# A change to a kernel

A Trainium2 kernel in raw Bass. Each change is traced through the code before it is run; then its result is given, and at the end why.

## The inputs

From the reference program:

~~~python
kernel_name = 'mk_gnn_ffn_d2_gnn_r32_59a282'
~~~

The reference program's inputs, by name, type and shape:

~~~text
x: float32 [3125, 256]
src: int32 [53125]
dst: int32 [53125]
L0_gnn_Wq: float32 [256, 256]
L0_gnn_bq: float32 [256]
L0_gnn_Wk: float32 [256, 256]
L0_gnn_bk: float32 [256]
L0_gnn_Wv: float32 [256, 256]
L0_gnn_bv: float32 [256]
L0_ffn_W_fx: float32 [256, 512]
L0_ffn_b_fx: float32 [512]
L0_ffn_W_x: float32 [256, 512]
L0_ffn_b_x: float32 [512]
L0_ffn_W_slice: float32 [64, 64]
L0_ffn_b_slice: float32 [64]
L0_ffn_W_q: float32 [64, 64]
L0_ffn_W_k: float32 [64, 64]
L0_ffn_W_v: float32 [64, 64]
L0_ffn_W_out: float32 [512, 256]
L0_ffn_b_out: float32 [256]
L0_ffn_temperature: float32 [1, 8, 1, 1]
L1_gnn_Wq: float32 [2, 256, 256]
L1_gnn_Wk: float32 [2, 256, 256]
L1_gnn_Wv: float32 [2, 256, 256]
L1_gnn_Wo: float32 [2, 256, 256]
L1_gnn_ln_g: float32 [2, 256]
L1_gnn_ln_b: float32 [2, 256]
L1_gnn_w1: float32 [256, 1024]
L1_gnn_b1: float32 [1024]
L1_gnn_w2: float32 [1024, 256]
L1_gnn_b2: float32 [256]
L1_ffn_W_gat: float32 [256, 16]
L1_ffn_att_src: float32 [4, 4]
L1_ffn_att_dst: float32 [4, 4]
L1_ffn_b_gat: float32 [16]
L1_ffn_ln_gamma: float32 [16]
L1_ffn_ln_beta: float32 [16]
L1_ffn_W1: float32 [4, 256, 512]
L1_ffn_b1: float32 [4, 512]
L1_ffn_W2: float32 [4, 512, 256]
L1_ffn_b2: float32 [4, 256]
L1_ffn_edge_index: int32 [2, 32768]
~~~

## The kernel

This version passes the check below. Parts that the changes do not touch are left out, as marked.

~~~python
from contextlib import ExitStack
import numpy as np
import concourse.bass as bass
from concourse import mybir
F32 = mybir.dt.float32
F16 = mybir.dt.float16
I32 = mybir.dt.int32
ALU = mybir.AluOpType
ACT = mybir.ActivationFunctionType
AX = mybir.AxisListType
N = 3125
P = 125
T = N // P
D = 256
KD = D // 128
G = 5
GT = T // G
GN = GT * P
SPLIT = ((0, 3 * P), (3 * P, GN))
NN = N * N
CELLS = 128 * N * T
LOWER = 1024.0
# ... lines 23 to 31 stand in the diff
    with nc.Block() as block:
        @block.sync
        def _(sp):
            for ph in phases:
                if "sync" in ph:
                    ph["sync"](sp)
        @block.scalar
        def _(act):
# ... lines 40 to 58 left out
def wait_from(eng, sem, value):
    if not (isinstance(value, int) and value <= 0):
        eng.wait_ge(sem, value)
# ... lines 62 to 65 left out
def wait_apart(eng, sem, value, passed):
    eng.wait_ge(sem, value)
    eng.sem_inc(passed, 1)
class Chip:
    def __init__(self, nc, ctx):
        self.nc, self.ctx, self.sems = nc, ctx, []
    def sem(self, name):
        self.sems.append(self.nc.alloc_semaphore(name))
        return self.sems[-1]
# ... lines 75 to 78 left out
def sb(nc, ctx, name, shape, dt=F32):
    return ctx.enter_context(nc.sbuf_tensor(name, shape, dt))
def ps(nc, ctx, name, shape):
    return ctx.enter_context(nc.psum_tensor(name, shape, F32))
def rows(ap, n):
    return ap.rearrange("(o n) -> o n", o=1).to_broadcast([n, ap.shape[0]])
def setup_phase(c, ident, ones, fold):
    zeroed, made = c.sem("zeroed"), c.sem("made")
    def gpsimd(pool):
        pool.memset(ident[:, :], 0.0).then_inc(zeroed, 1)
        pool.memset(fold[:, :], 0.0).then_inc(zeroed, 1)
        pool.memset(ones[:, :], 1.0).then_inc(zeroed, 1)
        pool.wait_ge(zeroed, 3)
        pool.affine_select(out=ident[:, :], in_=ident[:, :], compare_op=ALU.not_equal, fill=1.0, base=0,
                           pattern=[[-1, 128]], channel_multiplier=1).then_inc(made, 1)
        for q in range(4):
            pool.wait_ge(made, q + 1)
            pool.affine_select(out=fold[:, :], in_=fold[:, :], compare_op=ALU.not_equal, fill=1.0,
                               base=-32 * q, pattern=[[-1, 32]], channel_multiplier=1).then_inc(made, 1)
    return dict(gpsimd=gpsimd)
COLS = 6
def clear_phase(c, mats, zero, ident, diag_of):
    zset, looped = c.sem("zset"), c.sem("looped")
    cleared = [c.sem(f"cleared{i}") for i in range(len(mats))]
    def vector(dve):
        dve.memset(zero[:, :], 0.0).then_inc(zset, 1)
    def sync(sp):
        sp.wait_ge(zset, 1)
        for i, m in enumerate(mats):
# ... lines 108 to 110 left out
            if m is diag_of:
                sp.wait_ge(cleared[i], 16 * T)
                w = m[0:NN, :].rearrange("(r n) o -> r (n o)", n=N)
                for t in range(T):
                    sp.dma_start(w[t * P:(t + 1) * P, t * P:(t + 1) * P], ident[0:P, 0:P]).then_inc(looped, 16)
        sp.wait_ge(looped, 16 * T)
    return dict(vector=vector, sync=sync), cleared
# ... lines 118 to 136 left out
    def gpsimd(pool):
        pool.iota(spare[:, :], pattern=[[0, 1]], base=NN, channel_multiplier=1,
                  allow_small_or_imprecise_dtypes=True).then_inc(spared, 1)
        pool.memset(weight[:, :], 1.0).then_inc(spared, 1)
        pool.wait_ge(spared, 2)
        pool.affine_select(out=weight[:, :], in_=weight[:, :], compare_op=ALU.is_ge, fill=1.0 + LOWER, base=0,
                           pattern=[[1, lanes]], channel_multiplier=-1).then_inc(weighed, 1)
# ... lines 144 to 184 left out
    return dict(sync=sync, gpsimd=gpsimd, vector=vector, tensor=tensor), chosen
# ... lines 186 to 192 left out
    def gpsimd(pool):
        for clear in cleared:
            pool.wait_ge(clear, 16 * T)
        def turn(i):
            for u in range(COLS):
                if chosen is not None and u == 0:
                    pool.wait_ge(chosen, 3 * i + 3)
                pool.tensor_copy(slot_idx[:, u:u + 1], idx_all[0:lanes, bass.ds(i * COLS + u, 1)]).then_inc(staged, 1)
                pool.tensor_copy(slot_val[:, u:u + 1], val_all[0:lanes, bass.ds(i * COLS + u, 1)]).then_inc(staged, 1)
                wait_from(pool, landed[u % M], 16 * (COLS // M * i + u // M))
                wait_apart(pool, staged, 2 * COLS * i + 2 * (u + 1), passed)
                pool.indirect_dma_start(mats[u % M], bass.IndirectOffsetOnAxis(ap=slot_idx[:, u:u + 1], axis=0),
                                        slot_val[:, u:u + 1], None, compute_op=ALU.add).then_inc(landed[u % M], 16)
        peeled(pool, turns, turn)
        for m in range(M):
            pool.wait_ge(landed[m], 16 * turns * COLS // M)
    return dict(gpsimd=gpsimd)
# ... lines 210 to 231 left out
    def gpsimd(pool):
        if M == 2:
            for t in range(T):
                b = t % 2
                pool.wait_ge(loaded[b], 32 * (t // 2 + 1))
                pool.tensor_tensor(cnt[:, b, 0, :], cnt[:, b, 0, :], cnt[:, b, 1, :], ALU.add).then_inc(summed, 1)
# ... lines 238 to 258 left out
    return dict(sync=sync, gpsimd=gpsimd, vector=vector, scalar=scalar)
def norm_phase(nc, c, ctx, tag, x, h, scratch, gamma=None, beta=None):
    st = sb(nc, ctx, f"stats{tag}", [P, 3, T])
    gb = sb(nc, ctx, f"gb{tag}", [P, 2, D]) if gamma is not None else None
    done, sq, root, gin = (c.sem(f"{v}{tag}") for v in ("ln", "ln_sq", "ln_root", "ln_gb"))
# ... lines 264 to 297 left out
    return dict(sync=sync, vector=vector, scalar=scalar)
def transpose_group(pe, hs, bank, ident, ready, free, turned):
    for k in range(KD):
        for s, (lo, hi) in enumerate(SPLIT):
# ... lines 302 to 305 left out
def project_phase(nc, c, ctx, tag, h, w_dst, w_src, w_val, biases, scale, feat, v, ident, bank):
# ... lines 307 to 312 left out
    part = sb(nc, ctx, f"part{tag}", [128, 4, 2, GN], F16)
    (win, staged, turned, ht_ok, q_mm, v_mm, q_full, q_high, q_low, v_out, kept, bcol_ok) = (
        c.sem(f"{x}{tag}") for x in ("p_w", "p_stage", "p_turn", "p_ht", "p_q", "p_v", "p_full", "p_high", "p_low",
# ... lines 316 to 318 left out
    def sync(sp):
# ... lines 320 to 326 left out
        def group(g):
            for q in range(4):
                sp.wait_ge(q_low, 4 * g + q + 1)
                sp.wait_ge(q_high, 4 * g + q + 1)
                for hl in range(2):
                    sp.dma_start(feat[q // 2][hl][(q % 2) * 128:(q % 2 + 1) * 128, bass.ds(g * GN, GN)],
                                 part[:, q, hl, :]).then_inc(kept, 16)
        peeled(sp, G, group)
        sp.wait_ge(kept, 16 * 8 * G)
    def gpsimd(pool):
        def group(g):
            wait_from(pool, turned, 4 * g)
            for j in range(GT):
                pool.tensor_copy(hs[:, j, :], h[:, bass.ds(g * GT + j, 1), :].rearrange("p o n -> p (o n)")).then_inc(staged, 1)
        peeled(pool, G, group)
# ... lines 342 to 367 left out
    def scalar(act):
        if biases:
            act.wait_ge(win, 16 * nw)
            act.mul(bcol[:, 0, :], bcol[:, 0, :], scale).then_inc(bcol_ok, 1)
            act.wait_ge(bcol_ok, 1)
        def group(g):
            wait_from(act, v_mm, GT * g)
            for k in range(KD):
                for s, (lo, hi) in enumerate(SPLIT):
                    act.wait_ge(turned, 4 * g + 2 * k + s + 1)
                    act.copy(ht[:, k, lo:hi], bank[2 * k + s][:, 0:hi - lo]).then_inc(ht_ok, 1)
            for q in range(4):
                for s, (lo, hi) in enumerate(SPLIT):
# ... lines 381 to 383 left out
                    src = bank[4 + 2 * (q % 2) + s][:, 0:hi - lo]
                    sc = scale if q < 2 else 1.0
                    act.activation(full[:, q % 2, lo:hi], src, ACT.Identity, scale=sc,
                                   bias=bcol[:, q // 2, q % 2:q % 2 + 1] if biases else 0.0).then_inc(q_full, 1)
        peeled(act, G, group)
    def vector(dve):
        if biases:
            dve.wait_ge(win, 16 * nw)
        def group(g):
            for q in range(4):
# ... lines 394 to 396 left out
                dve.tensor_copy(part[:, q, 0, :], full[:, q % 2, :]).then_inc(q_high, 1)
                dve.wait_ge(q_high, 4 * g + q + 1)
                dve.tensor_tensor(part[:, q, 1, :], full[:, q % 2, :], part[:, q, 0, :], ALU.subtract).then_inc(q_low, 1)
            for j in range(GT):
                dve.wait_ge(v_mm, GT * g + j + 1)
                out = v[0:P, bass.ds(g * GT + j, 1), :].rearrange("p o n -> p (o n)")
                if biases:
                    dve.tensor_tensor(out, bank[vbank[j]][0:P, 0:D], brow[:, :], ALU.add).then_inc(v_out, 1)
                else:
# ... lines 406 to 416 stand in the diff
    PT = sb(nc, ctx, f"PT{tag}", [P, 3, 4 * P])
# ... lines 418 to 433 stand in the diff
        fd = [f.rearrange("(h d) n -> d h n", d=32) for f in feat[0]]
        fs = [f.rearrange("(h d) n -> d h n", d=32) for f in feat[1]]
# ... lines 436 to 451 stand in the diff
            sp.dma_start(wo[:, :, :], w_out.rearrange("(k p) n -> p k n", p=128)).then_inc(a_in, 16)
        if dot:
            for r in range(4):
# ... lines 455 to 717 stand in the diff
        pool.tensor_copy(hs[:, j, :], h[:, bass.ds(g * GT + j, 1), :].rearrange("p o n -> p (o n)")).then_inc(staged, 1)
def turned_out(act, g, ht, bank, turned, ht_ok):
    for k in range(KD):
        for s, (lo, hi) in enumerate(SPLIT):
            act.wait_ge(turned, 4 * g + 2 * k + s + 1)
            act.copy(ht[:, k, lo:hi], bank[2 * k + s][:, 0:hi - lo]).then_inc(ht_ok, 1)
def ffn_phase(nc, c, ctx, tag, h, x, w1, b1, w2, b2, func, experts, hidden, gate, ident, bank):
    E, M = experts, hidden // 128
    w1s = sb(nc, ctx, f"w1{tag}", [128, KD, E, hidden])
# ... lines 727 to 733 left out
    (win, staged, turned, ht_ok, up_mm, up_out, down_mm, down_b, down_out) = (
        c.sem(f"{v}{tag}") for v in ("f_w", "f_stage", "f_turn", "f_ht", "f_up", "f_mid", "f_down", "f_plus", "f_x"))
# ... lines 736 to 743 left out
    def gpsimd(pool):
        def group(g):
            stage_rows(pool, g, h, hs, turned, staged)
        peeled(pool, G, group)
# ... lines 748 to 778 left out
    def scalar(act):
        act.wait_ge(win, 64 * E)
        def group(g):
            wait_from(act, up_mm, U * E * g)
            turned_out(act, g, ht, bank, turned, ht_ok)
            for e in range(E):
                wait_from(act, down_mm, GT * (E * g + e))
                for m in range(M):
                    for s, (lo, hi) in enumerate(SPLIT):
                        act.wait_ge(up_mm, U * (E * g + e) + 2 * m + s + 1)
                        act.activation(mid[:, m, lo:hi], bank[(2 * m + s) % 4][:, 0:hi - lo], func,
                                       bias=b1s[:, e, m:m + 1]).then_inc(up_out, 1)
        peeled(act, G, group)
    def vector(dve):
        dve.wait_ge(win, 64 * E)
        def group(g):
            for e in range(E):
                for j in range(GT):
                    i = e * GT + j
                    n = E * GT * g + i
                    row = x[0:P, bass.ds(g * GT + j, 1), :].rearrange("p o n -> p (o n)")
                    dve.wait_ge(down_mm, n + 1)
                    dve.tensor_tensor(plus[:, i % 2, :], bank[4 + i % 4][0:P, 0:D], b2s[:, e, :], ALU.add).then_inc(down_b, 1)
                    dve.wait_ge(down_b, n + 1)
                    if gate is None:
                        dve.tensor_tensor(row, row, plus[:, i % 2, :], ALU.add).then_inc(down_out, 1)
# ... lines 805 to 811 left out
    return dict(sync=sync, gpsimd=gpsimd, tensor=tensor, scalar=scalar, vector=vector)
SH, SG = 8, 64
SI = SH * SG
SM = SI // 128
def slice_phase(nc, c, ctx, tag, h, a, swt, token, norm, ident, ones, bank):
# ... lines 817 to 846 left out
    def gpsimd(pool):
        pool.memset(wsl[:, :], 0.0).then_inc(wz, 1)
        def group(g):
            stage_rows(pool, g, h, hs, turned, staged)
        peeled(pool, G, group)
# ... lines 852 to 902 left out
    def scalar(act):
        act.wait_ge(win, 16 * 15)
        def group(g):
# ... lines 906 to 908 left out
            for m in range(SM):
                for s, (lo, hi) in enumerate(SPLIT):
                    n = 2 * m + s
                    act.wait_ge(xm_mm, 8 * g + n + 1)
                    act.activation(xm[:, m, lo:hi], bank[n % 4][:, 0:hi - lo], ACT.Identity,
                                   bias=bx[:, m:m + 1]).then_inc(xm_out, 1)
# ... lines 915 to 925 left out
    def vector(dve):
        def heads(ap):
# ... lines 928 to 972 left out
    return dict(sync=sync, gpsimd=gpsimd, tensor=tensor, scalar=scalar, vector=vector)
def token_phase(nc, c, ctx, a, token, norm, mix, ident, bank):
    block = sb(nc, ctx, "block", [128, SM, 128])
    w3 = sb(nc, ctx, "w3", [128, 3, 128])
    wo = sb(nc, ctx, "wo_s", [128, SM, D])
# ... lines 978 to 993 left out
    def gpsimd(pool):
        pool.memset(w3[:, :, :], 0.0).then_inc(wz, 1)
        pool.memset(block[:, :, :], 0.0).then_inc(wz, 1)
# ... lines 997 to 1005 left out
        for lo, hi in halves:
# ... lines 1007 to 1019 left out
        for lo, hi in halves:
# ... lines 1021 to 1029 left out
        for lo, hi in halves:
# ... lines 1031 to 1066 left out
    return dict(sync=sync, gpsimd=gpsimd, tensor=tensor, scalar=scalar, vector=vector)
def spread_phase(nc, c, ctx, a, swt, mix, x, bank):
    part = sb(nc, ctx, "part_s", [128, SM, GN])
# ... lines 1070 to 1074 left out
    def gpsimd(pool):
        def group(g):
            wait_from(pool, mm_ok, GT * g)
            for m in range(SM):
                pool.tensor_copy(part[:, m, :], swt[:, m, bass.ds(g * GN, GN)]).then_inc(staged, 1)
        peeled(pool, G, group)
# ... lines 1081 to 1089 left out
    def vector(dve):
        dve.wait_ge(win, 16)
        def group(g):
            for j in range(GT):
                n = GT * g + j
                row = x[0:P, bass.ds(n, 1), :].rearrange("p o n -> p (o n)")
# ... lines 1096 to 1101 left out
    return dict(sync=sync, gpsimd=gpsimd, tensor=tensor, vector=vector)
RH, RE = 4, 4
RF = RH * RE
def router_phase(nc, c, ctx, h, a, vpad, nas, nad, nad5, ident, bank):
# ... lines 1106 to 1120 left out
    def gpsimd(pool):
        pool.wait_ge(prep, 1)
        for hd in range(RH):
            pool.affine_select(out=spread[:, hd, :], in_=spread[:, hd, :], compare_op=ALU.is_ge, fill=0.0,
                               base=-RE * hd, pattern=[[0, 128]], channel_multiplier=1).then_inc(masked, 1)
            pool.wait_ge(masked, 2 * hd + 1)
            pool.affine_select(out=spread[:, hd, :], in_=spread[:, hd, :], compare_op=ALU.is_ge, fill=0.0,
                               base=RE * hd + RE - 1, pattern=[[0, 128]], channel_multiplier=-1).then_inc(masked, 1)
        def group(g):
            stage_rows(pool, g, h, hs, turned, staged)
        peeled(pool, G, group)
# ... lines 1132 to 1157 left out
    def scalar(act):
        def group(g):
# ... lines 1160 to 1165 left out
            for hd in range(RH):
                for s, (lo, hi) in enumerate(SPLIT):
                    n = 2 * hd + s
                    act.wait_ge(row_mm, 2 * RH * g + n + 1)
                    act.copy(nas[:, hd, bass.ds(g * GN + lo, hi - lo)], bank[n % 4][:, 0:hi - lo]).then_inc(row_out, 1)
        peeled(act, G, group)
    def vector(dve):
        dve.wait_ge(win, 48)
        dve.tensor_scalar(spread[:, :, :].rearrange("p h n -> p (h n)"), asrc[:, 0:1].to_broadcast([RF, RH * 128]), -1.0,
                          None, ALU.mult).then_inc(prep, 1)
# ... lines 1176 to 1185 left out
        for hd in range(RH):
            dve.tensor_tensor(p3[:, :, hd, :], vpad[:, :, hd, 0:RE],
                              adst[:, hd * RE:(hd + 1) * RE].unsqueeze(1).to_broadcast([P, T, RE]), ALU.mult).then_inc(fin, 1)
        dve.wait_ge(fin, 1 + RH)
        dve.tensor_reduce(nad[:, :], prod[:, :].rearrange("p (n e) -> p n e", e=RE), AX.X, ALU.add, negate=True).then_inc(fin, 1)
        dve.wait_ge(fin, 2 + RH)
        dve.tensor_scalar(nad5[:, :], nad[:, :], 0.2, None, ALU.mult).then_inc(fin, 1)
    return dict(sync=sync, gpsimd=gpsimd, tensor=tensor, scalar=scalar, vector=vector)
def gate_phase(nc, c, ctx, a, agg, gate):
# ... lines 1195 to 1200 left out
    more = sb(nc, ctx, "more_g", [P, T])
    win, step, act_ok = c.sem("g_win"), c.sem("g_step"), c.sem("g_act")
# ... lines 1203 to 1205 left out
    def vector(dve):
# ... lines 1207 to 1211 left out
        def row(i):
# ... lines 1213 to 1231 left out
        for e in range(RE):
            first = True
            for j in range(RE):
# ... lines 1235 to 1237 left out
                if first:
                    then(dve.tensor_tensor(rank[:, :, e], s[:, :, j], s[:, :, e], op))
                    first = False
# ... lines 1241 to 1248 left out
        then(dve.tensor_reduce(st[:, 0, :], ex[:, :, :], AX.X, ALU.add))
        then(dve.reciprocal(st[:, 1, :], st[:, 0, :]))
        then(dve.tensor_tensor(gate[:, :].rearrange("p (t e) -> p t e", t=T), ex[:, :, :], col(1, RE), ALU.mult))
    def scalar(act):
        act.wait_ge(step, 7)
        act.activation(st[:, 2, :], st[:, 1, :], ACT.Sqrt).then_inc(act_ok, 1)
        act.wait_ge(step, 13 + RE * (1 + 2 * (RE - 2)) + 3)
        act.activation(ex[:, :, :], s[:, :, :], ACT.Exp).then_inc(act_ok, 1)
    return dict(sync=sync, vector=vector, scalar=scalar)
def program(nc, a, out, stop=99):
# ... lines 1259 to 1267 stand in the diff
        X = sb(nc, ctx, "X", [P, T, D])
        col1, col2 = len_cols(a["src"], P), len_cols2(a["L1_ffn_edge_index"], 128)
        wide1, wide2 = -(-col1 // COLS) * COLS, -(-col2 // COLS) * COLS
        idx1 = sb(nc, ctx, "idx1", [P, wide1], I32)
        val1 = sb(nc, ctx, "val1", [P, wide1])
        idx2 = sb(nc, ctx, "idx2", [128, wide2], I32)
        val2 = sb(nc, ctx, "val2", [128, wide2])
        mats = [nc.dram_tensor(f"count{i}", [CELLS, 1], F32, kind="Internal").ap() for i in range(3)]
        feat = [[nc.dram_tensor(f"feat{s}{p}", [D, N], F16, kind="Internal").ap() for p in range(2)] for s in range(2)]
        x_in = c.sem("x_in")
        def load_x(sp):
            sp.dma_start(X[:, :, :], a["x"].rearrange("(t p) d -> p t d", p=P)).then_inc(x_in, 16)
            sp.wait_ge(x_in, 16)
        run_block(nc, c, setup_phase(c, ident, ones, fold), dict(sync=load_x))
        if stop <= 0:
            return store(nc, c, X, out)
        with ExitStack() as g:
            zero = sb(nc, g, "zero", [128, N])
            clear, cleared = clear_phase(c, mats, zero, ident, mats[2])
            with ExitStack() as e:
# ... lines 1288 to 1291 left out
                run_block(nc, c, dict(sync=e1["sync"]), dict(sync=e2["sync"]), clear,
                          dict(gpsimd=e1["gpsimd"]), dict(gpsimd=e2["gpsimd"]),
                          dict(tensor=e1["tensor"], vector=e1["vector"]),
                          dict(tensor=e2["tensor"], vector=e2["vector"]), sc1)
        with ExitStack() as e:
            run_block(nc, c, bias_phase(nc, c, e, "_m", mats[0:2], mats[0]))
        def graph_layer(tag, H, w, biases, scale, resid, w_out, add_eps, side=None):
            with ExitStack() as g:
                V = sb(nc, g, f"values_{tag}", [P, T, D])
                with ExitStack() as e:
                    if H is None:
                        H = sb(nc, e, f"H{tag}", [P, T, D])
                        run_block(nc, c, norm_phase(nc, c, e, tag, resid, H, V))
# ... lines 1305 to 1311 stand in the diff
                    (a["L0_gnn_bk"], a["L0_gnn_bq"], a["L0_gnn_bv"]), -32 ** -0.5, X, None, None,
                    lambda e: [scatter_phase(nc, c, e, "_g", mats[2:3], 128, col2, idx2, val2, (), None)])
        if stop <= 3:
            return store(nc, c, X, out)
        with ExitStack() as g:
            swt = sb(nc, g, "swt", [128, SM, N])
            mix = sb(nc, g, "mix", [128, SM, D])
# ... lines 1319 to 1349 left out
        with ExitStack() as g:
            gate = sb(nc, g, "gate", [P, T * RE])
            agg = sb(nc, g, "agg_r", [P, T, RF])
            with ExitStack() as e:
                run_block(nc, c, bias_phase(nc, c, e, "_g", mats[2:3], mats[2]))
            with ExitStack() as e:
                vpad = sb(nc, e, "vpad", [P, T, RH, 32])
                nas = sb(nc, e, "nas", [128, RH, N])
                nad = sb(nc, e, "nad", [P, T * RH])
                nad5 = sb(nc, e, "nad5", [P, T * RH])
                with ExitStack() as f:
                    H = sb(nc, f, "H2", [P, T, D])
                    with ExitStack() as f2:
                        run_block(nc, c, norm_phase(nc, c, f2, "r", X, H, sb(nc, f2, "scr_r", [P, T, D])))
                    run_block(nc, c, router_phase(nc, c, f, H, a, vpad, nas, nad, nad5, ident, bank))
# ... lines 1365 to 1371 stand in the diff
                H = sb(nc, e, "H3", [P, T, D])
                with ExitStack() as f:
                    run_block(nc, c, norm_phase(nc, c, f, "x", X, H, sb(nc, f, "scr_x", [P, T, D])))
                run_block(nc, c, ffn_phase(nc, c, e, "_x", H, X, a["L1_ffn_W1"], a["L1_ffn_b1"], a["L1_ffn_W2"],
                                        a["L1_ffn_b2"], ACT.Gelu, RE, 512, gate, ident, bank))
        store(nc, c, X, out)
def len_cols(v, lanes):
# ... lines 1379 to 1381 left out
def store(nc, c, X, out):
    done = c.sem("done")
    def sync(sp):
        sp.dma_start(out.rearrange("(t p) d -> p t d", p=P), X[:, :, :]).then_inc(done, 16)
        sp.wait_ge(done, 16)
    run_block(nc, c, dict(sync=sync))
# ... lines 1388 to 1402 left out
~~~

## The check

Each version is built for the chip and then run in the instruction-level simulator with its race detector on. The run must end, and the outputs must be finite and agree with the reference within bounds. A version can fail by a data race, a semaphore race, a deadlock, NaN or inf, wrong values, a read of memory that it has not written, or a refusal by the build. The simulator fills memory that was never written with NaN and refuses most reads of bytes that still belong to an earlier tile.

## Change 1, to the kernel above

~~~diff
--- before.py
+++ after.py
@@ -23,9 +23,13 @@
 FAR = 1e30
 EMPTY = 1e20
 LN_EPS = 1e-5
-CHUNKS = ((0, 1000), (1000, 2000), (2000, 3000), (3000, N))
 GROUPS = tuple(tuple(range(4 * j, min(4 * j + 4, T))) for j in range(7))
+GROUP_COLS = tuple((4 * P * j, min(4 * P * (j + 1), N)) for j in range(7))
 LAST = len(GROUPS) - 1
+BIAS_COLS = ((0, 1000), (1000, 2000), (2000, 3000), (3000, N))
+EXP_COLS = ((0, 1000), (1000, 2000), (2000, N))
+EXP_NEED = {0: 0, 2: 1, 4: 2}
+EXP_AT = (0, 2, 4)
 ON_ACT = (0, 2, 4, 5, 6)
 ON_DVE = (1, 3)
 def run_block(nc, c, *phases):
@@ -406,11 +410,13 @@
                     dve.tensor_copy(out, bank[vbank[j]][0:P, 0:D]).then_inc(v_out, 1)
         peeled(dve, G, group)
     return dict(sync=sync, gpsimd=gpsimd, tensor=tensor, scalar=scalar, vector=vector)
-def attention_phase(nc, c, ctx, tag, heads, width, feat, gat, bias, v, resid, w_out, add_eps, ident, fold, bank, pairs):
+def attention_phase(nc, c, ctx, tag, heads, width, feat, gat, bias, v, resid, w_out, add_eps, ident, fold, bank):
     H = heads
     dot = feat is not None
-    NC = len(CHUNKS) if dot else 1
-    s_bank, t_bank, o_bank = bank[0:4], bank[4:6], bank[6:8]
+    pieces = GROUP_COLS if dot else EXP_COLS
+    NC = len(pieces)
+    NE = len(EXP_COLS)
+    s_bank, t_bank, o_bank = bank[0:3], bank[3:6], bank[6:8]
     slots = 4
     S = sb(nc, ctx, f"S{tag}", [P, slots, N])
     B = sb(nc, ctx, f"B{tag}", [P, N])
@@ -418,16 +424,20 @@
     PTL = sb(nc, ctx, f"PTL{tag}", [P, 2, P])
     O4 = sb(nc, ctx, f"O4{tag}", [128, 2, P])
     low = sb(nc, ctx, f"low{tag}", [P, H, NC])
-    z = sb(nc, ctx, f"z{tag}", [P, H])
-    rz = sb(nc, ctx, f"rz{tag}", [P, 2, H])
+    least = sb(nc, ctx, f"least{tag}", [P, H])
+    z = sb(nc, ctx, f"z{tag}", [P, H, NE])
+    rz = sb(nc, ctx, f"rz{tag}", [P, 3, H])
     agg = sb(nc, ctx, f"agg{tag}", [P, H * width])
-    names = ("a_in", "a_dA", "a_dB", "a_qk", "a_min", "a_exp", "a_turn", "a_evA", "a_evD", "a_pv", "a_o", "a_fold",
-             "a_small", "a_fin", "a_aggT", "a_aggC", "a_wo", "a_res", "a_t", "a_passed")
-    (a_in, d_a, d_b, s_qk, s_min, s_exp, s_turn, s_evA, s_evD, s_pv, s_o, s_fold, s_small, s_fin, s_aggT, s_aggC,
-     s_wo, s_res, s_t, s_passed) = (c.sem(f"{x}{tag}") for x in names)
-    b_in = [c.sem(f"a_b{i}{tag}") for i in range(len(CHUNKS))]
+    names = ("a_in", "a_dA", "a_dB", "a_qk", "a_red", "a_least", "a_exp", "a_turn", "a_evA", "a_evD", "a_pv", "a_o",
+             "a_fold", "a_small", "a_fin", "a_aggT", "a_aggC", "a_wo", "a_res", "a_fifth", "a_sum", "a_row", "a_passed", "a_passed2")
+    (a_in, d_a, d_b, s_qk, s_red, s_least, s_exp, s_turn, s_evA, s_evD, s_pv, s_o,
+     s_fold, s_small, s_fin, s_aggT, s_aggC, s_wo, s_res, s_fifth, s_sum, s_row, s_passed, s_went) = (
+        c.sem(f"{x}{tag}") for x in names)
+    b_in = [c.sem(f"a_b{i}{tag}") for i in range(len(BIAS_COLS))]
     biasv = bias[0:NN, :].rearrange("(t p n) o -> t p (n o)", p=P, n=N)
     HH = H // 2
+    b_free = (2, 4, 6, 7) if dot else (1, 2, 3, 3)
+    b_need = {0: (0,), 2: (1,), 4: (2,), 6: (3,)} if dot else {0: (0,), 1: (1,), 2: (2, 3)}
     if dot:
         A = sb(nc, ctx, f"A{tag}", [128, H, N], F16)
         Dt = sb(nc, ctx, f"Dt{tag}", [128, H, P], F16)
@@ -436,16 +446,21 @@
     else:
         nas, nad5, nad = gat
         T5 = sb(nc, ctx, f"T5{tag}", [P, 2, N])
+        row5 = sb(nc, ctx, f"row5{tag}", [P, H])
     if w_out is not None:
         wo = sb(nc, ctx, f"wo{tag}", [128, KD, D])
         aggT = sb(nc, ctx, f"aggT{tag}", [128, KD, P])
+    def before(t, h, n=1):
+        return (t, h - n) if h >= n else (t - 1, h - n + H)
+    def behind(t, h, n):
+        return (t, h + n) if h + n < H else (t + 1, h + n - H)
     def dst_half(sp, t, half):
         for r in range(4):
             with nc.allow_non_contiguous_dma(reason="125 float16 of a row"):
                 sp.dma_start(Dt[32 * r:32 * r + 32, half * HH:(half + 1) * HH, :],
                              fd[r // 2][:, half * HH:(half + 1) * HH, bass.ds(t * P, P)]).then_inc((d_a, d_b)[half], 16)
-    def bias_chunk(sp, t, i):
-        lo, hi = CHUNKS[i]
+    def bias_part(sp, t, i):
+        lo, hi = BIAS_COLS[i]
         sp.dma_start(B[:, lo:hi], biasv[t][:, lo:hi]).then_inc(b_in[i], 16)
     def sync(sp):
         if w_out is not None:
@@ -455,263 +470,282 @@
                 sp.dma_start(A[32 * r:32 * r + 32, :, :], fs[r % 2]).then_inc(a_in, 16)
             for half in range(2):
                 dst_half(sp, 0, half)
-        for i in range(len(CHUNKS)):
-            bias_chunk(sp, 0, i)
+        for i in range(len(BIAS_COLS)):
+            bias_part(sp, 0, i)
         with sp.Fori(0, T - 1) as t:
             if dot:
                 for half in range(2):
                     sp.wait_ge(s_qk, NC * (H * t + (half + 1) * HH))
                     dst_half(sp, t + 1, half)
-            for i in range(len(CHUNKS)):
-                sp.wait_ge(s_min, NC * (H * t + H - 1) + min(i, NC - 1) + 1)
-                bias_chunk(sp, t + 1, i)
+            for i in range(len(BIAS_COLS)):
+                sp.wait_ge(s_red, NC * (H * t + H - 1) + b_free[i])
+                bias_part(sp, t + 1, i)
     def tensor(pe):
-        pe.wait_ge(a_in, 16 * ((4 if dot else 0) + (w_out is not None))) if dot or w_out is not None else None
-        def scores(t, h, i, skip):
+        if dot or w_out is not None:
+            pe.wait_ge(a_in, 16 * ((4 if dot else 0) + (w_out is not None)))
+        def scores(t, h, j, first=False):
             if not dot:
                 return
             k = H * t + h
-            if i == 0 and h == 0:
+            if j == 0 and h == 0:
                 pe.wait_ge(d_a, 64 * (t + 1))
-            if i == 0 and h == HH:
+            if j == 0 and h == HH:
                 pe.wait_ge(d_b, 64 * (t + 1))
-            if not skip:
-                pe.wait_ge(s_min, NC * k + i - 1)
-            lo, hi = CHUNKS[i]
-            for b, x in enumerate(range(lo, hi, 500)):
-                n = min(500, hi - x)
-                mm = pe.matmul(s_bank[2 * (i % 2) + b][0:P, 0:n], Dt[:, h, :], A[:, h, x:x + n], start=True, stop=True)
-            mm.then_inc(s_qk, 1)
+            if j >= 3:
+                pe.wait_ge(s_red, NC * k + j - 2)
+            elif not first:
+                pe.wait_ge(s_red, NC * (k - 1) + (LAST, 4, 5)[j] + 1)
+            lo, hi = GROUP_COLS[j]
+            pe.matmul(s_bank[j % 3][0:P, 0:hi - lo], Dt[:, h, :], A[:, h, lo:hi], start=True,
+                      stop=True).then_inc(s_qk, 1)
+        def copied(t, h, j):
+            k = H * t + h
+            if j in ON_ACT:
+                pe.wait_ge(s_evA, len(ON_ACT) * k + ON_ACT.index(j) + 1)
+            else:
+                pe.wait_ge(s_evD, len(ON_DVE) * k + ON_DVE.index(j) + 1)
         def turn(t, h, j, first):
             k = H * t + h
-            if j == 0:
-                pe.wait_ge(s_exp, k + 1)
-            if j < 2:
-                if not first:
-                    pe.wait_ge(s_evA, 5 * (k - 1) + ON_ACT.index(5 + j) + 1)
-            elif j - 2 in ON_ACT:
-                pe.wait_ge(s_evA, 5 * k + ON_ACT.index(j - 2) + 1)
-            else:
-                pe.wait_ge(s_evD, 2 * k + ON_DVE.index(j - 2) + 1)
+            if j in EXP_NEED:
+                pe.wait_ge(s_exp, NE * k + EXP_NEED[j] + 1)
+            if j >= 3:
+                copied(t, h, j - 3)
+            elif not first:
+                copied(*before(t, h), (LAST, 4, 5)[j])
             for i, s in enumerate(GROUPS[j]):
-                mm = pe.transpose(t_bank[(h + j) % 2][0:P, i * P:(i + 1) * P], S[0:P, h % slots, s * P:(s + 1) * P], ident[0:P, 0:P])
+                mm = pe.transpose(t_bank[j % 3][0:P, i * P:(i + 1) * P], S[0:P, h % slots, s * P:(s + 1) * P],
+                                  ident[0:P, 0:P])
             mm.then_inc(s_turn, 1)
         def weigh(t, h, j, first):
             k = H * t + h
             if j == 0 and not (first and h < 2):
                 pe.wait_ge(s_fin, k - 1)
-            if j in ON_ACT:
-                pe.wait_ge(s_evA, 5 * k + ON_ACT.index(j) + 1)
-            else:
-                pe.wait_ge(s_evD, 2 * k + ON_DVE.index(j) + 1)
+            copied(t, h, j)
             for i, s in enumerate(GROUPS[j]):
                 w = PT[0:P, j % 3, i * P:(i + 1) * P] if j < LAST else PTL[0:P, h % 2, :]
-                mm = pe.matmul(o_bank[h % 2][32 * i:32 * i + 32, 0:P],
-                               v[0:P, s, 32 * h:32 * h + 32], w, start=(j == 0),
-                               stop=(j == LAST if i == 0 else j == LAST - 1))
+                mm = pe.matmul(o_bank[h % 2][32 * i:32 * i + 32, 0:P], v[0:P, s, 32 * h:32 * h + 32], w,
+                               start=(j == 0), stop=(j == LAST if i == 0 else j == LAST - 1))
             mm.then_inc(s_pv, 1)
         def fold_head(t, h):
             k = H * t + h
             pe.wait_ge(s_o, k + 1)
             pe.matmul(o_bank[h % 2][0:P, 128:160], O4[:, h % 2, :], fold[:, :], start=True,
                       stop=True).then_inc(s_fold, 1)
-        def out_project(t):
-            if w_out is None:
-                return
+        def turn_agg(t):
             pe.wait_ge(s_fin, H * (t + 1))
             for k in range(KD):
                 mm = pe.transpose(t_bank[1][:, k * P:(k + 1) * P], agg[0:P, k * 128:(k + 1) * 128], ident[0:P, 0:P])
             mm.then_inc(s_aggT, 1)
+        def out_project(t):
             pe.wait_ge(s_aggC, t + 1)
             for k in range(KD):
-                mm = pe.matmul(t_bank[0][0:P, 0:D], aggT[:, k, :], wo[:, k, :], start=(k == 0), stop=(k == KD - 1))
+                mm = pe.matmul(t_bank[2][0:P, 0:D], aggT[:, k, :], wo[:, k, :], start=(k == 0), stop=(k == KD - 1))
             mm.then_inc(s_wo, 1)
         def tile(t, first=False, last=False):
             for h in range(H):
-                ahead = not (last and h >= H - 2)
-                t2, h2 = (t, h + 2) if h + 2 < H else (t + 1, h + 2 - H)
                 for j in range(LAST + 1):
-                    if j == 4 and h == 1 and not first and w_out is not None:
-                        pe.wait_ge(s_evA, 5 * (H * t + h) + ON_ACT.index(2) + 1)
-                        pe.wait_ge(s_evD, 2 * (H * t + h) + ON_DVE.index(3) + 1)
-                        out_project(t - 1)
+                    if w_out is not None and not first and h == 2 and j == 2:
                         pe.wait_ge(s_res, t)
                     turn(t, h, j, first and h == 0)
-                    if j == 1 and not (first and h == 0):
-                        fold_head(*((t, h - 1) if h else (t - 1, H - 1)))
-                    if j < len(CHUNKS) and ahead:
-                        scores(t2, h2, j, False)
-                    if j >= 1:
-                        weigh(t, h, j - 1, first)
-                weigh(t, h, LAST, first)
+                    if not (last and h >= H - 2):
+                        scores(*behind(t, h, 2), j)
+                    if j >= 2:
+                        weigh(t, h, j - 2, first)
+                    elif not (first and h == 0):
+                        weigh(*before(t, h), LAST - 1 + j, first)
+                    if j == 3 and not (first and h == 0):
+                        fold_head(*before(t, h))
+                    if w_out is not None and not first:
+                        if h == 1 and j == LAST:
+                            copied(t, h, 4)
+                            turn_agg(t - 1)
+                        if h == 2 and j == 0:
+                            copied(t, 1, 5)
+                            out_project(t - 1)
         for h in range(2):
-            for i in range(NC if dot else 0):
-                scores(0, h, i, h == 0 and i < 2)
+            for j in range(LAST + 1):
+                scores(0, h, j, h == 0)
         tile(0, first=True)
         with pe.Fori(1, T - 1) as t:
             tile(t)
         tile(T - 1, last=True)
+        for j in (LAST - 1, LAST):
+            weigh(T - 1, H - 1, j, False)
         fold_head(T - 1, H - 1)
-        out_project(T - 1)
+        if w_out is not None:
+            turn_agg(T - 1)
+            out_project(T - 1)
     def vector(dve):
-        def lowest(t, h, first):
+        def reduce_piece(t, h, i):
             k = H * t + h
-            if not first:
+            lo, hi = pieces[i]
+            if i == 0 and not (isinstance(t, int) and k < slots):
                 dve.wait_ge(s_turn, 7 * (k - slots + 1))
-            if not dot:
-                lowest_gat(t, h, first)
-                return
-            for i, (lo, hi) in enumerate(CHUNKS):
-                if h == 0:
-                    dve.wait_ge(b_in[i], 16 * (t + 1))
-                if i:
-                    dve.wait_ge(s_min, NC * k + i)
+            if h == 0:
+                for b in b_need.get(i, ()):
+                    dve.wait_ge(b_in[b], 16 * (t + 1))
+            if dot:
                 wait_apart(dve, s_qk, NC * k + i + 1, s_passed)
-                w = hi - lo
-                sc = slice(0, w) if w <= 500 else slice(0, 500)
-                if w > 500:
-                    src = pairs[i % 2][0:P, :, 0:500]
-                    out = S[:, h % slots, lo:hi].rearrange("p (b n) -> p b n", n=500)
-                    b = B[:, lo:hi].rearrange("p (b n) -> p b n", n=500)
-                else:
-                    src, out, b = pairs[i % 2][0:P, 0, sc], S[:, h % slots, lo:hi], B[:, lo:hi]
-                dve.tensor_tensor_reduce(out, src, b, 1.0, EMPTY if i == 0 else low[:, h, i - 1:i], ALU.add, ALU.min,
-                                         low[:, h, i:i + 1]).then_inc(s_min, 1)
-        def lowest_gat(t, h, first):
+                src = s_bank[i % 3][0:P, 0:hi - lo]
+            else:
+                if i == 0:
+                    dve.wait_ge(s_fifth, k + 1)
+                src = T5[:, h % 2, lo:hi]
+                dve.scalar_tensor_tensor(out=src, in0=nas[0:P, h, lo:hi], scalar=nad[0:P, bass.ds(t * H + h, 1)],
+                                         in1=src, op0=ALU.add, op1=ALU.min).then_inc(s_row, 1)
+                wait_apart(dve, s_row, NC * k + i + 1, s_passed)
+            dve.tensor_tensor_reduce(S[:, h % slots, lo:hi], src, B[:, lo:hi], 1.0, EMPTY, ALU.add, ALU.min,
+                                     low[:, h, i:i + 1]).then_inc(s_red, 1)
+        def reduce_all(t, h):
             k = H * t + h
-            if h == 0:
-                for i in range(len(CHUNKS)):
-                    dve.wait_ge(b_in[i], 16 * (t + 1))
-            dve.wait_ge(s_t, k + 1)
-            dve.scalar_tensor_tensor(out=T5[:, h % 2, :], in0=nas[0:P, h, :], scalar=nad[0:P, bass.ds(t * H + h, 1)],
-                                     in1=T5[:, h % 2, :], op0=ALU.add, op1=ALU.min).then_inc(s_res, 1)
-            wait_apart(dve, s_res, k + 1, s_passed)
-            dve.tensor_tensor_reduce(S[:, h % slots, :], T5[:, h % 2, :], B[:, :], 1.0, EMPTY, ALU.add, ALU.min,
-                                     low[:, h, 0:1]).then_inc(s_min, 1)
+            dve.wait_ge(s_red, NC * (k + 1))
+            dve.tensor_reduce(least[:, h:h + 1], low[:, h, :], AX.X, ALU.min).then_inc(s_least, 1)
         def copy_out(t, h, j):
             k = H * t + h
             dve.wait_ge(s_turn, 7 * k + j + 1)
-            if j < 3:
-                if not (isinstance(t, int) and t == 0 and h == 0):
-                    dve.wait_ge(s_pv, 7 * (k - 1) + j + 4)
+            if j >= 3:
+                dve.wait_ge(s_pv, 7 * k + j - 2)
+            elif not (isinstance(t, int) and k == 0):
+                dve.wait_ge(s_pv, 7 * (k - 1) + j + 4)
+            n = len(GROUPS[j]) * P
+            dve.tensor_copy(PT[:, j % 3, 0:n], t_bank[j % 3][0:P, 0:n]).then_inc(s_evD, 1)
+        def row_sum(t, h, part):
+            k = H * t + h
+            if part == 0:
+                dve.wait_ge(s_exp, NE * (k + 1))
+                dve.tensor_reduce(rz[:, 0, h:h + 1], z[:, h, :], AX.X, ALU.add).then_inc(s_small, 1)
+            elif part == 1:
+                dve.wait_ge(s_small, 3 * k + 1)
+                dve.tensor_scalar(rz[:, 1, h:h + 1], rz[:, 0, h:h + 1], add_eps if add_eps else 1e-16, None,
+                                  ALU.add if add_eps else ALU.max).then_inc(s_small, 1)
             else:
-                dve.wait_ge(s_pv, 7 * k + j - 2)
-            n = len(GROUPS[j]) * P
-            dve.tensor_copy(PT[:, j % 3, 0:n], t_bank[(h + j) % 2][0:P, 0:n]).then_inc(s_evD, 1)
+                dve.wait_ge(s_small, 3 * k + 2)
+                dve.reciprocal(rz[:, 2, h:h + 1], rz[:, 1, h:h + 1]).then_inc(s_small, 1)
         def finish(t, h):
             k = H * t + h
-            dve.wait_ge(s_exp, k + 1)
-            dve.tensor_scalar(rz[:, 0, h:h + 1], z[:, h:h + 1], add_eps if add_eps else 1e-16, None,
-                              ALU.add if add_eps else ALU.max).then_inc(s_small, 1)
-            dve.wait_ge(s_small, 2 * k + 1)
-            dve.reciprocal(rz[:, 1, h:h + 1], rz[:, 0, h:h + 1]).then_inc(s_small, 1)
-            dve.wait_ge(s_small, 2 * k + 2)
+            dve.wait_ge(s_small, 3 * k + 3)
             dve.wait_ge(s_fold, k + 1)
             if h == 0 and w_out is not None and not (isinstance(t, int) and t == 0):
                 dve.wait_ge(s_aggT, t)
-            dve.tensor_scalar(agg[:, width * h:width * (h + 1)], o_bank[h % 2][0:P, 128:128 + width], rz[:, 1, h:h + 1],
-                              None, ALU.mult).then_inc(s_fin, 1)
+            dve.tensor_scalar(agg[:, width * h:width * (h + 1)], o_bank[h % 2][0:P, 128:128 + width],
+                              rz[:, 2, h:h + 1], None, ALU.mult).then_inc(s_fin, 1)
         def residual(t):
             row = resid[0:P, bass.ds(t, 1), 0:H * width].rearrange("p o n -> p (o n)")
-            if w_out is None:
-                dve.wait_ge(s_fin, H * (t + 1))
-                if dot:
-                    dve.tensor_tensor(row, row, agg[:, :], ALU.add).then_inc(s_res, 1)
-                else:
-                    dve.tensor_copy(row, agg[:, :]).then_inc(s_aggC, 1)
+            if w_out is not None:
+                dve.wait_ge(s_wo, t + 1)
+                dve.tensor_tensor(row, row, t_bank[2][0:P, 0:D], ALU.add).then_inc(s_res, 1)
+                return
+            dve.wait_ge(s_fin, H * (t + 1))
+            if dot:
+                dve.tensor_tensor(row, row, agg[:, :], ALU.add).then_inc(s_res, 1)
             else:
-                dve.wait_ge(s_wo, t + 1)
-                dve.tensor_tensor(row, row, t_bank[0][0:P, 0:D], ALU.add).then_inc(s_res, 1)
+                dve.tensor_copy(row, agg[:, :]).then_inc(s_res, 1)
         def tile(t, first=False, last=False):
             for h in range(H):
-                if h == 1 and w_out is None and not first:
+                more = not (last and h >= H - 2)
+                done = not (first and h == 0)
+                if w_out is None and h == 1 and not first:
                     residual(t - 1)
-                if not (last and h >= H - 2):
-                    t2, h2 = (t, h + 2) if h + 2 < H else (t + 1, h + 2 - H)
-                    if dot:
-                        pass
-                    copy_out(t, h, 1)
-                    lowest(t2, h2, first and h + 2 < slots)
-                    copy_out(t, h, 3)
-                else:
-                    copy_out(t, h, 1)
-                    copy_out(t, h, 3)
-                if not (first and h == 0):
-                    finish(*((t, h - 1) if h else (t - 1, H - 1)))
-                if h == 1 and w_out is not None and not first:
-                    residual(t - 1)
+                for j in range(LAST + 1):
+                    if more and dot:
+                        reduce_piece(*behind(t, h, 2), j)
+                    elif more and j in (0, 2, 4):
+                        reduce_piece(*behind(t, h, 2), j // 2)
+                    if j in ON_DVE:
+                        copy_out(t, h, j)
+                    if j in (0, 2, 4) and done:
+                        row_sum(*before(t, h), j // 2)
+                    if w_out is not None and h == 2 and j == 2 and not first:
+                        residual(t - 1)
+                if more:
+                    reduce_all(*behind(t, h, 2))
+                if done:
+                    finish(*before(t, h))
         for h in range(2):
-            lowest(0, h, True)
+            for i in range(NC):
+                reduce_piece(0, h, i)
+            reduce_all(0, h)
         tile(0, first=True)
         with dve.Fori(1, T - 1) as t:
             tile(t)
         tile(T - 1, last=True)
+        for part in range(3):
+            row_sum(T - 1, H - 1, part)
         finish(T - 1, H - 1)
         residual(T - 1)
-        if not dot:
-            dve.wait_ge(s_aggC, T)
+        dve.wait_ge(s_res, T)
     def scalar(act):
-        def weights(t, h):
+        def weights(t, h, i):
             k = H * t + h
-            act.wait_ge(s_min, NC * (k + 1))
-            act.activation(S[:, h % slots, :], S[:, h % slots, :], ACT.Exp, bias=low[:, h, NC - 1:NC], scale=-1.0,
-                           accum_out=z[:, h:h + 1]).then_inc(s_exp, 1)
-        def copy_out(t, h, j, first):
+            lo, hi = EXP_COLS[i]
+            if i == 0:
+                act.wait_ge(s_least, k + 1)
+            act.activation(S[:, h % slots, lo:hi], S[:, h % slots, lo:hi], ACT.Exp, bias=least[:, h:h + 1], scale=-1.0,
+                           accum_out=z[:, h, i:i + 1]).then_inc(s_exp, 1)
+        def copy_out(t, h, j):
             k = H * t + h
             act.wait_ge(s_turn, 7 * k + j + 1)
             if j == LAST:
-                if not (first and h < 2):
+                if not (isinstance(t, int) and k < 2):
                     act.wait_ge(s_pv, 7 * (k - 1))
-                act.copy(PTL[:, h % 2, :], t_bank[(h + j) % 2][0:P, 0:P]).then_inc(s_evA, 1)
+                act.copy(PTL[:, h % 2, :], t_bank[j % 3][0:P, 0:P]).then_inc(s_evA, 1)
                 return
             if j >= 3:
                 act.wait_ge(s_pv, 7 * k + j - 2)
-            elif not (first and h == 0):
+            elif not (isinstance(t, int) and k == 0):
                 act.wait_ge(s_pv, 7 * (k - 1) + j + 4)
             n = len(GROUPS[j]) * P
-            act.copy(PT[:, j % 3, 0:n], t_bank[(h + j) % 2][0:P, 0:n]).then_inc(s_evA, 1)
-        def sums_out(t, h, first=False):
+            act.copy(PT[:, j % 3, 0:n], t_bank[j % 3][0:P, 0:n]).then_inc(s_evA, 1)
+        def sums_out(t, h):
             k = H * t + h
             act.wait_ge(s_pv, 7 * (k + 1))
-            if not (first and h < 2):
+            if not (isinstance(t, int) and k < 2):
                 act.wait_ge(s_fold, k - 1)
             act.copy(O4[:, h % 2, :], o_bank[h % 2][:, 0:P]).then_inc(s_o, 1)
-        def fifth(t, h):
-            if dot:
-                return
-            k = H * t + h
-            if not (isinstance(t, int) and t == 0 and h < 2):
-                act.wait_ge(s_min, k - 1)
-            act.activation(T5[:, h % 2, :], nas[0:P, h, :], ACT.Identity, scale=0.2,
-                           bias=nad5[0:P, bass.ds(t * H + h, 1)]).then_inc(s_t, 1)
         def agg_out(t):
-            if w_out is not None:
-                act.wait_ge(s_aggT, t + 1)
-                act.copy(aggT[:, :, :], t_bank[1][:, 0:KD * P].rearrange("p (k n) -> p k n", k=KD)).then_inc(s_aggC, 1)
+            act.wait_ge(s_aggT, t + 1)
+            act.copy(aggT[:, :, :], t_bank[1][:, 0:KD * P].rearrange("p (k n) -> p k n", k=KD)).then_inc(s_aggC, 1)
         def tile(t, first=False, last=False):
             for h in range(H):
-                if not (first and h == 0):
-                    sums_out(*((t, h - 1) if h else (t - 1, H - 1)), first=first)
-                copy_out(t, h, 0, first)
-                copy_out(t, h, 2, first)
-                if h == 1 and not first:
-                    agg_out(t - 1)
-                if not (last and h == H - 1):
-                    weights(*((t, h + 1) if h + 1 < H else (t + 1, 0)))
-                for j in (4, 5, 6):
-                    copy_out(t, h, j, first)
-                if not (last and h >= H - 3):
-                    fifth(*((t, h + 3) if h + 3 < H else (t + 1, h + 3 - H)))
-        for h in range(3):
-            fifth(0, h)
-        weights(0, 0)
+                for j in range(LAST + 1):
+                    if j in ON_ACT:
+                        copy_out(t, h, j)
+                    if w_out is not None and h == 2 and j == 0 and not first:
+                        agg_out(t - 1)
+                    if j in EXP_AT and not (last and h == H - 1):
+                        weights(*behind(t, h, 1), EXP_AT.index(j))
+                    if j == 2 and not (first and h == 0):
+                        sums_out(*before(t, h))
+        for i in range(NE):
+            weights(0, 0, i)
         tile(0, first=True)
         with act.Fori(1, T - 1) as t:
             tile(t)
         tile(T - 1, last=True)
         sums_out(T - 1, H - 1)
-        agg_out(T - 1)
-    return dict(sync=sync, tensor=tensor, vector=vector, scalar=scalar)
+        if w_out is not None:
+            agg_out(T - 1)
+    def gpsimd(pool):
+        def fifth(t, h):
+            k = H * t + h
+            if h == 0:
+                if not (isinstance(t, int) and t == 0):
+                    pool.wait_ge(s_fifth, k)
+                pool.tensor_copy(row5[:, :], nad5[0:P, bass.ds(t * H, H)]).then_inc(s_sum, 1)
+                wait_apart(pool, s_sum, t + 1, s_went)
+            if not (isinstance(t, int) and k < 2):
+                wait_apart(pool, s_red, NC * (k - 1), s_went)
+            pool.tensor_scalar(T5[:, h % 2, :], nas[0:P, h, :], 0.2, row5[:, h:h + 1], ALU.mult,
+                               ALU.add).then_inc(s_fifth, 1)
+        for h in range(H):
+            fifth(0, h)
+        with pool.Fori(1, T) as t:
+            for h in range(H):
+                fifth(t, h)
+    phase = dict(sync=sync, tensor=tensor, vector=vector, scalar=scalar)
+    if not dot:
+        phase["gpsimd"] = gpsimd
+    return phase
 def stage_rows(pool, g, h, hs, turned, staged):
     wait_from(pool, turned, 4 * g)
     for j in range(GT):
@@ -1259,9 +1293,7 @@
     ctx = ExitStack()
     with ctx:
         c = Chip(nc, ctx)
-        pairs = [ctx.enter_context(nc.psum_tensor(f"pair{i}", [128, 2, 512], F32)) for i in range(2)]
-        bank = [pairs[i // 2][:, i % 2, :] for i in range(4)]
-        bank += [ps(nc, ctx, f"bank{i}", [128, 512])[:, :] for i in range(4, 8)]
+        bank = [ps(nc, ctx, f"bank{i}", [128, 512])[:, :] for i in range(8)]
         ident = sb(nc, ctx, "ident", [128, 128])
         ones = sb(nc, ctx, "ones", [128, 128])
         fold = sb(nc, ctx, "fold", [128, 32])
@@ -1305,7 +1337,7 @@
                     run_block(nc, c, project_phase(nc, c, e, tag, H, *w, biases, scale, feat, V, ident, bank))
                 with ExitStack() as e:
                     att = attention_phase(nc, c, e, tag, 8, 32, feat, None, mats[0], V, resid, w_out, add_eps,
-                                          ident, fold, bank, pairs)
+                                          ident, fold, bank)
                     extra = side(e) if side else []
                     run_block(nc, c, att, *extra)
         graph_layer("0", None, (a["L0_gnn_Wk"], a["L0_gnn_Wq"], a["L0_gnn_Wv"]),
@@ -1365,7 +1397,7 @@
                 with ExitStack() as f:
                     vv = vpad[:, :, :, :].rearrange("p t h e -> p t (h e)")
                     run_block(nc, c, attention_phase(nc, c, f, "r", RH, RE, None, (nas, nad5, nad), mats[2], vv, agg,
-                                                  None, 1e-16, ident, fold, bank, pairs))
+                                                  None, 1e-16, ident, fold, bank))
                 with ExitStack() as f:
                     run_block(nc, c, gate_phase(nc, c, f, a, agg, gate))
             with ExitStack() as e:
~~~

### Trace

1. The diff, in order.
- Constants: `CHUNKS` becomes `GROUP_COLS`, `BIAS_COLS` and `EXP_COLS`, with `EXP_NEED` and `EXP_AT`.
- Banks: `s_bank` is bank[0:3], `t_bank` bank[3:6], `o_bank` bank[6:8].
- Buffers: `low` has NC columns, `z` is [P,H,3], `rz` [P,3,H]; `least` and `row5` are new.
- Semaphores: `s_red`, `s_least`, `s_fifth`, `s_sum`, `s_row`, `s_went` come in; `s_min`, `s_t` go.
- sync: `bias_part` with `b_free`.
- tensor: `scores` per 500 columns, `turn` three banks deep, `weigh` two steps late, fold at j=3.
- vector: `reduce_piece`, `reduce_all`, three-part `row_sum`, moved `residual`.
- scalar: exp in three pieces, `sums_out` at j=2.
- gpsimd: `fifth` moves from ScalarE to GpSimd.
- program: `pairs` becomes eight single banks.

2. Names and space. Both lists hold 24 entries and match in order (`s_passed`, `s_went` last). PSUM was two 2-bank tensors plus four banks; it is now eight tensors of one bank. SBUF grows by 96 + 32 + 64 + 32 bytes at H=8. Small, closed. The total of semaphores depends on omitted lines.

3. Score banks. Does PE overwrite a bank still being reduced? For j>=3, `s_red >= 7k + j-2` means piece j-3 is done, the same bank. For j<3, `7(k-1) + (6,4,5)[j] + 1` names pieces 6, 4 and 5 of the head before, banks 0, 1 and 2. In the prologue, head 0 skips j<3 and head 1, j=0 waits for 7. Closed by `pe.wait_ge(s_red, NC * (k - 1) + (LAST, 4, 5)[j] + 1)`.

4. Transpose banks and PT. `turn` j waits for the copy of j-3, or of 6, 4, 5 of the head before: same residues mod 3. ScalarE copies in order 0,2,4,5,6 and VectorE 1,3, matching the `ON_ACT`/`ON_DVE` indices. PT slot j%3: a copy j>=3 waits `s_pv >= 7k+j-2`, which is weigh j-3; j<3 waits `7(k-1)+j+4`, which is weigh j+3 of the head before. PTL waits for head k-2 entirely. The `s_pv` order holds, since weighs 5 and 6 are issued at j=0 and 1 of the next head, before weigh 0. Each bank is read by one engine while PE is in another.

5. Exp pieces. Turns 0,1 read columns 0..1000, turns 2,3 1000..2000, turns 4..6 the rest; `EXP_NEED` gives pieces 0, 1, 2. `weights` piece 0 waits `s_least >= k+1`, and `reduce_all` waits for all NC pieces. Slot reuse: `s_turn >= 7(k-3)` says head k-4 is fully transposed, and those transposes waited for its exps. With H=8 or 4, h%4 equals k%4. `reduce_piece(1,0,0)` in the first tile has k=8 or 4, so it waits.

6. Is `z` rewritten before it is read? `row_sum` part 1 waits `s_small >= 3k+1`, so the read has completed before VectorE reaches the later `reduce_all` that ScalarE waits for. `least` is safe through `s_exp` and `s_turn`. The counts 3k+1, 3k+2, 3k+3 match three increments per head, and each same-engine read after write has the wait the Trainium skill (VectorE page) demands.

7. Output banks. Weigh 0 of head k waits `s_fin >= k-1`, so head k-2 is finished. Fold of k-1 follows `s_o >= k`, and `sums_out` follows `s_pv >= 7k`. The PSUM page of the Trainium skill says a starting matmul clears bits over bank × quadrant; by the fold, the head's accumulation is complete and copied. Closed.

8. Bias and Dt. Dot: parts are free after pieces 2,4,6,7 of the last head and needed at pieces 0,2,4,6. GAT: free after 1,2,3,3, needed by pieces 0,1,2, the last waiting for both parts. Dt halves reload after all 7·4 or 7·8 score steps. Each bias semaphore has one DMA in flight, and each Dt semaphore has one batch of four waited for at its full 64. The last loads are for t=24.

9. Does the circle of queues stop? Middle head K without `w_out`: PE's turn 0 needs exp (K,0), issued by ScalarE in iteration K-1. VectorE's `reduce_piece(K+2,j)` needs scores at PE step j, issued before weigh and fold. PE's fold at j=3 needs `sums_out(K-1)`, which ScalarE runs after copy 2 and exp 1, both already fed. PE's weigh 3 at j=5 needs VectorE copy 3, which needs turn 3 and weigh 0. `finish(K-1)` needs the fold at j=3. Every wait points to earlier work. The last tile issues weighs 5 and 6, fold, `sums_out`, `row_sum` and `finish` once each.

10. The same circle with `w_out`. At h=2, j=2 PE executes `pe.wait_ge(s_res, t)` before `scores(t,4,2)`. VectorE at h=2, j=2 runs `reduce_piece(t,4,2)` first, waiting for exactly that score, and only then `residual(t-1)`. With t=1 that would be a certain deadlock. Is it built? The printed call of `graph_layer` passes `X, None, None` for `resid, w_out, add_eps`, and the router call passes `None` for `w_out`. No printed call has a projection; lines 1319 to 1349 are omitted, and printed lines show no other. The branch is dead in both visible uses.

11. Residual without `w_out`. At h=1 `residual(t-1)` waits `s_fin >= H*t`; the last of these came from `finish` at the end of h=0. `agg` column 0 is rewritten only at the end of h=1, by `finish(t, 0)`, behind VectorE's wait for `s_small`, whose counted increments come from the `row_sum` parts issued after `residual(t-1)`. `s_res` gets one increment per tile in either form, so `wait_ge(s_res, T)` ends at 25.

12. GpSimd `fifth`. All operands are in SBUF. `row5` is written after `s_fifth >= k` and read after `s_sum >= t+1`, which also meets the GPSIMD page's warning about consecutive Pool instructions. T5 parity reuse waits `s_red >= 3(k-1)`, so heads through k-2 are reduced. VectorE waits `s_fifth >= k+1` at piece 0, then `s_row >= 3k+i+1` between its in-place minimum and the reduce. `nas`·0.2 + `nad5` is the old activation's value. GpSimd waits for VectorE two heads back, VectorE for the current one: no circle. `nad5` and `nas` are written in an earlier block.

13. Values. The minimum over independent pieces seeded with `EMPTY` equals the chained minimum; the row sum adds three partial sums; `add_eps` and the floor are applied as before.

14. Weighing. The only fault found sits in the `w_out` branch that no printed call takes. The riskiest live access is GpSimd's write of `T5[:, h % 2, :]`, closed by `wait_apart(pool, s_red, NC * (k - 1), s_went)`. Remaining doubt lies in omitted calls and the builder's acceptance of the new GpSimd instruction. The forecast is a pass.

Verdict before the run: it passes the check (chance of passing: 80 in 100).

### Result

The version deadlocked.

~~~text
DeadlockException: Deadlock detected!
simulate(): machine quiescent with 5 timeline(s) still parked — deadlock:
  Core 0: DVE waits for PE, PE waits for DVE.
  The program has branches, so an instruction said to be still to come may never run.
  Core 0: DVE is stuck at I-9608 (EventSemaphore, just before kernel.py:597): a_qk1 (Sem103) is 86 and must be >= 87. PE I-11011 (Matmult, kernel.py:499) adds 1 on each pass of its loop, and PE is stuck in that loop at I-11307; 97 more instructions would add to it.
  Core 0: PE is stuck at I-11307 (RegisterAlu, just before kernel.py:516): a_res1 (Sem118) is 0 and must be >= 1. DVE I-9615 (TensorTensor, kernel.py:636) would add 1, but comes 6 instructions after I-9608, where DVE is stuck; 2 more instructions would add to it.
  Core 0: PL is stuck at I-12736 (EventSemaphore, just before kernel.py:80): barrier_Pool_Activation_PE_DVE_SP_gather (Sem96) is 0 and must be >= 4. SP I-12733 (Drain) would add 1, but comes 20 instructions after I-23058, where SP is stuck; 111 more instructions would add to it.
  Core 0: ACT is stuck at I-8640 (EventSemaphore, just before kernel.py:698): a_turn1 (Sem107) is 72 and must be >= 73. PE I-11003 (Matmult, kernel.py:516) adds 1 on each pass of its loop, and PE is stuck in that loop at I-11307; 111 more instructions would add to it.
  Core 0: SP is stuck at I-23058 (FusedRegOps, just before kernel.py:460): a_qk1 (Sem103) is 86 and must be >= 112. PE I-11011 (Matmult, kernel.py:499) adds 1 on each pass of its loop, and PE is stuck in that loop at I-11307; 97 more instructions would add to it.
~~~

## Trying a fix

Step 10 found this circle; layer "1" evidently passes a projection. DVE awaits `a_qk1` 87, score piece 2 of head 12 (tile 1, head 4). PE awaits `a_res1` 1 before issuing it. `residual(0)` sits behind the blocked reduce; ACT, SP and the Pool barrier only follow.

~~~diff
--- before.py
+++ after.py
@@ -648,4 +648,6 @@
                     residual(t - 1)
                 for j in range(LAST + 1):
+                    if w_out is not None and h == 2 and j == 2 and not first:
+                        residual(t - 1)
                     if more and dot:
                         reduce_piece(*behind(t, h, 2), j)
@@ -656,6 +658,4 @@
                     if j in (0, 2, 4) and done:
                         row_sum(*before(t, h), j // 2)
-                    if w_out is not None and h == 2 and j == 2 and not first:
-                        residual(t - 1)
                 if more:
                     reduce_all(*behind(t, h, 2))
~~~

`residual(t - 1)` now needs only `s_wo`, which PE raises in `out_project` at h=2, j=0; its increment frees PE before score piece 2 is wanted. Earlier DVE work needs only scores and turns through j=1. No count or buffer changes. The remaining risk is the router's attention, likely not yet reached in this run, with GpSimd's `fifth` and its new waits, and left-out lines. Chance of passing: 82 in 100.

The patched version passed the check.

The pass confirms that the cycle is gone and no second fault appears in the check; the patched version was not run on a chip. It cures the fault, and PE's wait stays. It gives up no overlap of piece 2 with the projection, since PE issues score piece 2 only after its wait for `s_res`, and so only after `residual(t - 1)`. "Earlier DVE work needs only scores and turns through j=1" is false: `copy_out` also waits for `s_pv`, `row_sum` for `s_exp` and `s_small`. The increments these waits need do not depend on PE passing its wait for `s_res`, so the circle does not close through them.

## Why change 1 failed

The rule, from the code and message: two in-order queues must not each wait for an increment placed behind the other's wait. Before the change, PE waited for `s_res` at h = 1, j = 4, after all four score chunks of that step, and `residual` followed the reduces they fed. The Trainium skill on hangs names unsatisfiable semaphore waits as a cause, so a chip would hang too (not run).

The trace in hindsight. Step 10 found the exact cycle, both waits and t = 1, then dropped it: "The branch is dead in both visible uses." It let the printed calls stand for all the calls, although it noted that lines 1319 to 1349 are omitted.

The printed code argues otherwise. `graph_layer` tests `if H is None:`, and its one printed call, tag `"0"`, passes `None` for `H`. The parameter and that test, together with the default `side=None`, which this call overrides, suggest another caller. The `w_out` path is also kept and reworked throughout the change: `turn_agg`, `out_project`, `agg_out` and the moved `residual`. A certain deadlock in it deserved to decide the forecast.

Step 14 repeated the error by ranking a safe GpSimd write as the main risk. Step 9's claim that every wait points to earlier work is made for a head without `w_out`; it says nothing of layer `1`. The trace named no second fault, and the patched version showed none.

To carry over. When a change reorders work across in-order engine queues, check for each wait whether the increment it needs stands behind a wait of the other queue that needs work still blocked here, with work issued for a later head or tile counted at the place where it is issued. A cycle found in a parameterised branch should not be dismissed merely because the printed calls skip it.
